# A change to a kernel

A Trainium2 kernel in raw Bass. Each change is traced through the code before it is run; then its result is given, and at the end why.

## The inputs

From the reference program:

~~~python
kernel_name = 'mk_decoder_postln_d1_seqx_r4_8f1ff5'
~~~

The reference program's inputs, by name, type and shape:

~~~text
x: float32 [32, 256, 256]
ctx_1024: float32 [32, 256, 256]
mask_BxS2_bk1: bool [32, 256]
L0_attn_ln1_w: float32 [4, 256]
L0_attn_conv_w: float32 [4, 256, 4]
L0_attn_conv_b: float32 [4, 256]
L0_attn_wi: float32 [4, 4, 64, 64]
L0_attn_wf: float32 [4, 4, 64, 64]
L0_attn_wz: float32 [4, 4, 64, 64]
L0_attn_wo: float32 [4, 4, 64, 64]
L0_attn_rker: float32 [4, 4, 64, 4, 64]
L0_attn_cell_b: float32 [4, 4, 4, 64]
L0_attn_gn_w: float32 [4, 256]
L0_attn_ln2_w: float32 [4, 256]
L0_attn_ff_up: float32 [4, 256, 672]
L0_attn_ff_down: float32 [4, 336, 256]
L0_attn_post_w: float32 [256]
L0_xattn_Wq: float32 [256, 1024]
L0_xattn_Wkv: float32 [256, 2048]
L0_xattn_Wo: float32 [1024, 256]
L0_xattn_bo: float32 [256]
L0_ffn_w_gate: float32 [1024, 256]
L0_ffn_w_up: float32 [1024, 256]
L0_ffn_w_down: float32 [256, 1024]
~~~

## The kernel

This version passes the check below. Parts that the changes do not touch are left out, as marked.

~~~python
# ... lines 1 to 4 stand in the diff
F32 = mybir.dt.float32
F16 = mybir.dt.float16
BF16 = mybir.dt.bfloat16
U8 = mybir.dt.uint8
U32 = mybir.dt.uint32
ACT = mybir.ActivationFunctionType
ALU = mybir.AluOpType
AX_X = mybir.AxisListType.X
P = 128
B, S, D = 32, 256, 256
LAYERS, HEADS, DH, TAPS, UP = 4, 4, 64, 4, 336
HALF = D // P
GATES = 4
T = 8
# ... lines 19 to 29 stand in the diff
FF_SCALE = 64.0
D_MIN = -40.0
GW = LAYERS * HALF * B
EPS = 1e-5
NEVER = -1e30
AHEADS, ADH = 16, 64
INNER = AHEADS * ADH
APAIRS = AHEADS // 2
FF = 1024
KT = S // P
# ... lines 40 to 42 left out
ENGINES, DMA = 4, 16
LOG_EXP = "natural_log_exp_and_others"
def build(nc, a, out):
    x1 = nc.dram_tensor("x1_scratch", [P, HALF, B, SPAN], F32, kind="Internal").ap()
# ... lines 47 to 50 left out
def slstm(nc, ctx, a, x1):
    def sb(name, shape, dt=F32):
        return ctx.enter_context(nc.sbuf_tensor(name, shape, dt))
    def sem(name):
        return ctx.enter_context(nc.semaphore(name))
    bank = ctx.enter_context(nc.psum_tensor("banks", [P, 8, 512], F32))
# ... lines 57 to 69 left out
    mean_all = sb("mean_over_features", [P, P])
    mean_head = sb("mean_over_head", [P, P])
# ... lines 72 to 79 stand in the diff
    xn = sb("normed_with_history", [P, LAYERS, HALF, HIST + TOK])
    xs = sb("convolved", [P, LAYERS, W])
# ... lines 82 to 84 left out
    y = sb("cell_out", [P, LAYERS, HALF, T, B])
    hid = sb("hidden", [UT, UTILES * TOK])
# ... lines 87 to 92 left out
    x_old = sb("x_for_output", [P, W])
    x_new = x_old[:].rearrange("p (h b t) -> p h b t", h=HALF, b=B)
# ... lines 95 to 109 left out
    ff_loaded = sem("feed_forward_loaded")
    const_step = sem("constants_step")
# ... lines 112 to 114 left out
    turn_go, turn_begun = sem("turn_go"), sem("turn_begun")
# ... lines 116 to 119 left out
    x_loaded, x_old_loaded, x_stored, x_copied = tsem("x_loaded"), tsem("x_old_loaded"), tsem("x1_stored"), tsem("x_copied")
# ... lines 121 to 167 left out
    def fed(l):
        return (l + 1) % LAYERS + 1
# ... lines 170 to 176 stand in the diff
        @block.sync
        def _(sp_):
            def x_slot(k):
                return a["x"][bass.ds(k, 1)].rearrange("k p n -> p (k n)")
            for dst, src in loads:
# ... lines 182 to 188 stand in the diff
                sp_.dma_start(wg[r, :, :, :, r], a["gate_w"][s]).then_inc(w_loaded, DMA)
                for l in range(LAYERS):
                    sp_.dma_start(rk_tmp[r, l, 0:GATES * HALF * DH].rearrange(
                        "p (g h o) -> p g h o", g=GATES, h=HALF), a["rker"][s][:, l]).then_inc(rk_loaded, DMA)
            sp_.wait_ge(const_ready, 1)
# ... lines 194 to 200 stand in the diff
                sp_.dma_start(xr_old[:, 0, :], x_slot(k + (XFIRST - 1))).then_inc(x_loaded, DMA)
                sp_.wait_ge(cen1_ready, 1)
                sp_.dma_start(xr[:, 0, :], x_slot(k + (XFIRST + 1))).then_inc(x_loaded, DMA)
                sp_.wait_ge(out_step, OUT_OPS)
                sp_.dma_start(x1[:, :, :, bass.ds(k * T, T)], x_new).then_inc(x_stored, DMA)
                sp_.wait_ge(x_old_loaded, DMA)
                sp_.wait_ge(x_copied, DMA)
                sp_.wait_ge(x_loaded, 2 * DMA)
                sp_.wait_ge(x_stored, DMA)
# ... lines 210 to 218 stand in the diff
            def feature_mean(b, src, l, done):
                for h in range(HALF):
                    mm = nc.tensor.matmul(bank[:, b, 0:TOK], mean_all[:], half(src, l, h), start=h == 0, stop=h == HALF - 1)
                mm.then_inc(done, 1)
# ... lines 223 to 228 left out
            def gate_inputs(n):
# ... lines 230 to 236 left out
                for j, g in enumerate(pair):
                    for h in range(HALF):
                        src = xn[:, l, h, HIST:] if n < LAYERS else half(xs, l, h)
                        mm = nc.tensor.matmul(bank[:, gate_banks(n) + j, h * TOK:(h + 1) * TOK], wg[:, l, g, h, :], src,
# ... lines 241 to 250 left out
            def recurrence(t, b):
                if t == 0 and b == 0:
                    pe.wait_ge(state_reset, RESETS)
                for part in range(3):
                    w, hh = ((rk_hi, h_hi), (rk_lo, h_hi), (rk_hi, h_lo))[part]
# ... lines 256 to 289 left out
            def up(l):
# ... lines 291 to 302 left out
                for j in range(2 * UTILES):
                    for n, (w, x) in enumerate(parts):
                        for h in range(HALF):
                            mm = nc.tensor.matmul(bank[0:UT, up_bank(l) + j // 2, (j % 2) * TOK:(j % 2 + 1) * TOK],
# ... lines 307 to 309 left out
            def down(l):
                pe.wait_ge(hid_lo_done, fed(l))
                parts = ((down_hi, hid_hi), (down_lo, hid_hi), (down_hi, hid_lo))
                for h in range(HALF):
                    for n, (w, x) in enumerate(parts):
                        for j in range(UTILES):
                            mm = nc.tensor.matmul(bank[:, up_bank(l), h * TOK:(h + 1) * TOK], w[:, l, j, h * P:(h + 1) * P],
# ... lines 317 to 329 left out
                pe.wait_ge(out_step, 9)
                feature_mean(OUT_VAR, sq, LAST, var_out)
# ... lines 332 to 338 stand in the diff
                    head_mean(l)
# ... lines 340 to 379 left out
                var1(2)
# ... lines 381 to 387 stand in the diff
            last_mean()
# ... lines 389 to 392 left out
        def _(act):
# ... lines 394 to 408 left out
            def inputs_hi(n):
                l, pair = n % LAYERS, (2, 3) if n < LAYERS else (0, 1)
                act.wait_ge(gates_ready, n + 1)
                for j, g in enumerate(pair):
                    for h in range(HALF):
                        nc.scalar.activation(wx_hi[:, g, l, h].rearrange("p t b -> p (t b)"),
                                             bank[:, gate_banks(n) + j, h * TOK:(h + 1) * TOK], ACT.Identity,
                                             bias=cell_b[:, l, g, h:h + 1]).then_inc(wx_hi_done, 1)
# ... lines 417 to 482 left out
            def out_rstd(v, b, n):
                act.wait_ge(var_out, n)
                log_var(LAST, b, 0, TOK, 0, out_step)
                act.wait_ge(out_step, v)
# ... lines 487 to 493 stand in the diff
                for l in range(2):
# ... lines 495 to 543 left out
                step_sigmoids(7)
# ... lines 545 to 551 stand in the diff
            out_square(1)
# ... lines 553 to 556 left out
        def _(dve):
# ... lines 558 to 683 left out
            def out_norm():
                dve.wait_ge(out_step, 11)
                for h in range(HALF):
                    nc.vector.tensor_tensor(x_new[:, h].rearrange("p b t -> p t b"),
                                            half(cen, LAST, h).rearrange("p (t b) -> p t b", t=T),
                                            rs[:, LAST, 0:TOK].rearrange("p (t b) -> p t b", t=T), ALU.mult).then_inc(out_step, 1)
            nc.vector.memset(wg[:], 0.0).then_inc(w_zeroed, 1)
            dve.wait_ge(ff_loaded, DMA * 2 * LAYERS)
            n = 0
            for part in range(2):
                for l in range(LAYERS):
                    for hi, lo, src in (
# ... lines 696 to 702 stand in the diff
                            nc.vector.scalar_tensor_tensor(out=lo, in0=src, scalar=FF_SCALE, in1=hi, op0=ALU.mult,
                                                           op1=ALU.subtract).then_inc(const_step, 1)
                n += 2 * LAYERS
                dve.wait_ge(const_step, n)
            for buf, v in ((rk_hi, 0.0), (rk_lo, 0.0), (xr, 0.0), (xr_old, 0.0), (xm, 0.0), (x2_hi, 0.0), (x2_lo, 0.0), (xn, 0.0), (xs, 0.0), (y, 0.0), (h_hi, 0.0),
                           (h_lo, 0.0), (cs, 0.5), (ls, 0.0), (mean_all, 1.0 / D), (mean_head, 0.0), (keep, 1.0), (drop, 0.0),
# ... lines 709 to 731 left out
            for part in range(2):
                for l in range(LAYERS):
                    for s in range(2):
# ... lines 735 to 738 left out
                        if part == 0:
                            nc.vector.tensor_copy(hi, src).then_inc(const_step, 1)
                        else:
                            nc.vector.tensor_tensor(lo, src, hi, ALU.subtract).then_inc(const_step, 1)
                n += 2 * LAYERS
# ... lines 744 to 750 stand in the diff
                for l in range(LAYERS):
# ... lines 752 to 802 left out
                norm1(3)
# ... lines 804 to 810 stand in the diff
            residual(3)
# ... lines 812 to 816 left out
        def _(pool):
# ... lines 818 to 840 left out
            def feed_in_lo(l):
                pool.wait_ge(x2_hi_done, l + 1)
                nc.gpsimd.tensor_tensor(x2_lo[:, x2_slot(l), :], cen[:, l, :], x2_hi[:, x2_slot(l), :], ALU.subtract).then_inc(x2_lo_done, 1)
            nc.gpsimd.memset(ones[:], 1.0).then_inc(ones_ready, 1)
            pool.wait_ge(ones_ready, 1)
# ... lines 846 to 852 stand in the diff
                dp = drop[:, bass.ds(k, 1), :].rearrange("p k l -> p (k l)")[:, :, None].broadcast_to([P, LAYERS, GW // LAYERS])
                for buf in (h_hi, h_lo, ls):
                    v = buf[:].rearrange("p (l n) -> p l n", l=LAYERS)
                    nc.gpsimd.tensor_tensor(v, v, kp, ALU.mult).then_inc(state_reset, 1)
# ... lines 857 to 886 left out
                pool.wait_ge(grow_step, GROW_OPS * T)
                pool.sem_inc(turn_done, 1)
def attend_and_feed(nc, ctx, a, x1, out):
    def sb(name, shape, dt=F32):
        return ctx.enter_context(nc.sbuf_tensor(name, shape, dt))
    def sem(name):
        return ctx.enter_context(nc.semaphore(name))
# ... lines 894 to 904 stand in the diff
    w_lo = sb("qkv_weights_lo", [P, 3, HALF, INNER], F16)
    wo = sb("wo", [P, APAIRS, D])
    bo = sb("bo", [P, D])
# ... lines 908 to 915 left out
    mask_words = sb("mask_words", [P, KT * B // 4], U32)
    mask_u8 = mask_words[:].bitcast(U8).rearrange("p (k b) -> p k b", k=KT)
    top = sb("score_top", [P, KT, B])
    onesf = sb("ones_f32", [P, P])
# ... lines 920 to 937 stand in the diff
    x2 = sb("x2", [P, QT, D])
# ... lines 939 to 947 left out
    gate = sb("gate", [P, QT, FF])
    hf = sb("hidden_f32", [P, QT, FF])
    hq = sb("hidden_quant", [P, QT, FF], BF16)
    hqt = sb("hidden_features", [P, QT, FF // P, P], BF16)
    z = sb("x2_plus_ff", [P, QT, D])
    res = sb("result", [P, PER, QT, D])
    w_loaded, const_step, consts, ones_ready, ident_ready = (sem("w2_loaded"), sem("const2_step"), sem("const2_ready"),
# ... lines 955 to 968 stand in the diff
    rstd_step, x2_done, quant_step = psem("rstd_step"), psem("x2_done"), psem("quant_step")
    xqt_ready, xqt_done = psem("xqt_ready"), psem("xqt_done")
    gu_ready, gate_done, h_done, hquant_step = psem("gu_ready"), psem("gate_done"), psem("h_done"), psem("hquant_step")
    hqt_ready, hqt_done = psem("hqt_ready"), psem("hqt_done")
    down_ready, z_done, zmv_done, zrstd_step, res_done = (psem("down_ready"), psem("z_done"), psem("zmv_done"),
                                                          psem("zrstd_step"), psem("res_done"))
    numbers = [s.num for s in pass_sems]
# ... lines 976 to 987 stand in the diff
        def _(sp):
            for dst, src in ((w_tmp[0].rearrange("p (h n) -> p h n", h=HALF), a["wq"]),
                             (w_tmp[1].rearrange("p (h n) -> p h n", h=HALF), a["wkv"][:, :, 0:INNER]),
                             (w_tmp[2].rearrange("p (h n) -> p h n", h=HALF), a["wkv"][:, :, INNER:]), (wo[:], a["wo"]), (bo[:], a["bo"].broadcast_to([P, D])),
# ... lines 992 to 999 left out
            def load_next(nxt, j):
                sp.wait_ge(inputs_used, j + 1)
                sp.dma_start(xb[:, j], x1[:, :, bass.ds(nxt, 1), FIRST:FIRST + S].rearrange(
                    "p h o s -> p h (o s)")).then_inc(in_loaded[j], DMA)
                sp.dma_start(cb[:, j], a["ctx"][:, :, bass.ds(nxt, 1)].rearrange("p h o s -> p h (o s)")).then_inc(in_loaded[j], DMA)
            def store(batch, j):
                for tt in range(QT):
# ... lines 1007 to 1036 stand in the diff
            nc.gpsimd.memset(onesb[:], 1.0).then_inc(ones_ready, 1)
            pool.wait_ge(ones_ready, 2)
# ... lines 1039 to 1041 left out
            def split_inputs(j, step, n):
                for m, src in enumerate((xb, cb)):
# ... lines 1044 to 1066 stand in the diff
        def _(pe):
            def unit(j, u):
# ... lines 1069 to 1081 stand in the diff
                    for i in range(2):
                        for part, (w_, x_) in enumerate(parts):
                            for h in range(HALF):
                                mm = nc.tensor.matmul(bank[:, b, i * S:(i + 1) * S],
                                                      w_[:, m, h, (2 * n + i) * P:(2 * n + i + 1) * P], x_[:, j, src, h, :],
                                                      start=part == 0 and h == 0, stop=part == 2 and h == HALF - 1)
                else:
                    kt, c = n // 2, n % 2
                    for part, (w_, x_) in enumerate(parts):
                        for h in range(HALF):
                            mm = nc.tensor.matmul(bank[:, b, :], x_[:, j, src, h, kt * P:(kt + 1) * P],
                                                  w_[:, m, h, c * 512:(c + 1) * 512], start=part == 0 and h == 0,
                                                  stop=part == 2 and h == HALF - 1)
                mm.then_inc(unit_ready, 1)
            def scores(j, i):
# ... lines 1097 to 1131 stand in the diff
            def residual(j):
                if j > 0:
                    pe.wait_ge(xa_done, QT * j)
                for tt in range(QT):
                    for h in range(HALF):
                        mm = nc.tensor.matmul(out_region(tt)[:, h * P:(h + 1) * P], xb[:, j, h, tt * P:(tt + 1) * P], identf[:],
# ... lines 1138 to 1144 stand in the diff
                if pair == APAIRS - 1:
                    mm.then_inc(att_ready, 1)
            def transpose_x(j):
                for tt in range(QT):
# ... lines 1149 to 1151 left out
                    for h in range(HALF):
                        mm = nc.tensor.transpose(bank[:, FFB + tt, :].bitcast(BF16)[:, h * P:(h + 1) * P],
                                                 xq[:, tt, h * P:(h + 1) * P], identb[:])
                    mm.then_inc(xqt_ready, 1)
            def feed_in(j, r):
# ... lines 1157 to 1161 left out
                for m in range(2):
                    w_ = ff_t[:, m, :].rearrange("p (h n) -> p h n", h=HALF)
                    for h in range(HALF):
                        mm = nc.tensor.matmul(bank[:, FFB + m, :], xqt[:, tt, h, :], w_[:, h, c * 512:(c + 1) * 512],
                                              start=h == 0, stop=h == HALF - 1)
                mm.then_inc(gu_ready, 1)
            def transpose_h(j):
                for tt in range(QT):
                    pe.wait_ge(hquant_step, QUANT * QT * j + (QUANT - 1) * QT + tt + 1)
                    for c in range(FF // P):
                        mm = nc.tensor.transpose(bank[:, FFB + tt, :].bitcast(BF16)[:, c * P:(c + 1) * P],
                                                 hq[:, tt, c * P:(c + 1) * P], identb[:])
                    mm.then_inc(hqt_ready, 1)
            def feed_out(j):
                for tt in range(QT):
                    pe.wait_ge(hqt_done, QT * j + tt + 1)
                    w_ = ff_t[:, 2, :].rearrange("p (c n) -> p c n", c=FF // P)
                    for c in range(FF // P):
                        mm = nc.tensor.matmul(bank[:, FFB + tt, 0:D], hqt[:, tt, c, :], w_[:, c, :], start=c == 0,
# ... lines 1181 to 1189 left out
            with pe.Fori(0, PASSES) as k:
                pe.wait_ge(pass_go, k + 1)
                pe.sem_inc(pass_begun, 1)
                for j in range(PER):
# ... lines 1194 to 1205 left out
                    unit(j, 11)
                    residual(j)
# ... lines 1208 to 1216 stand in the diff
                            feed_out(j)
                        if pair > 0:
                            out_project(j, pair - 1)
                    out_project(j, APAIRS - 1)
                pe.wait_ge(att_ready, PER)
                pe.sem_inc(pass_done, 1)
            pe.wait_ge(pass_go, PASSES + 1)
            pe.sem_inc(pass_begun, 1)
            transpose_x(0)
            for r in range(ROUNDS):
                feed_in(0, r)
            transpose_h(0)
            feed_out(0)
# ... lines 1230 to 1239 stand in the diff
                    nc.scalar.activation(rstd[:, tt, :], mv[:, tt, 1:2], ACT.Ln, bias=eps[:]).then_inc(step, 1)
                for tt in range(QT):
                    act.wait_ge(step, 2 * QT * j + tt + 1)
                    nc.scalar.activation(rstd[:, tt, :], rstd[:, tt, :], ACT.Exp, scale=-0.5).then_inc(step, 1)
# ... lines 1244 to 1248 left out
            def silu(j, r):
                tt, c = r // 2, r % 2
                act.wait_ge(gu_ready, ROUNDS * j + r + 1)
                nc.scalar.activation(gate[:, tt, c * 512:(c + 1) * 512], bank[:, FFB, :], ACT.Silu,
                                     scale=deq[:, tt, 0:1]).then_inc(gate_done, 1)
            def h_features(j):
                for tt in range(QT):
                    act.wait_ge(hqt_ready, QT * j + tt + 1)
                    nc.scalar.activation(hqt[:, tt].rearrange("p c n -> p (c n)"), bank[:, FFB + tt, :].bitcast(BF16),
                                         ACT.Copy).then_inc(hqt_done, 1)
# ... lines 1259 to 1266 stand in the diff
                act.sem_inc(pass_begun, 1)
                nc.scalar.preload_act_table_set(LOG_EXP)
                for j in range(PER):
# ... lines 1270 to 1274 left out
                    for r in range(ROUNDS):
# ... lines 1276 to 1278 left out
                    for u in range(10, UNITS):
                        unit_hi(j, u)
# ... lines 1281 to 1295 stand in the diff
                act.wait_ge(zrstd_step, 2 * PER * QT)
                act.sem_inc(pass_done, 1)
            act.wait_ge(pass_go, PASSES + 1)
            act.sem_inc(pass_begun, 1)
# ... lines 1300 to 1302 left out
            for r in range(ROUNDS):
                silu(0, r)
            nc.scalar.preload_act_table_set(LOG_EXP)
            h_features(0)
            rstds(0, zmv_done, zrstd_step, mv)
# ... lines 1308 to 1318 stand in the diff
                                               scalar=-CLIP / S_SCALE, in1=t_, op0=ALU.max, op1=ALU.min).then_inc(clip_done, 1)
            def mean_var(j, src, src_done, done):
                for tt in range(QT):
                    if src_done is not None:
                        dve.wait_ge(src_done, QT * j + tt + 1)
                    elif j > 0:
# ... lines 1325 to 1362 left out
            def quantise_h(j, stages):
# ... lines 1364 to 1370 stand in the diff
                dve.wait_ge(gate_done, ROUNDS * j + r + 1)
                nc.vector.scalar_tensor_tensor(out=hf[:, tt, c * 512:(c + 1) * 512], in0=bank[:, FFB + 1, :], scalar=deq[:, tt, 1:2],
                                               in1=gate[:, tt, c * 512:(c + 1) * 512], op0=ALU.mult, op1=ALU.mult).then_inc(h_done, 1)
            def fed(j):
                for tt in range(QT):
                    dve.wait_ge(down_ready, QT * j + tt + 1)
# ... lines 1377 to 1384 stand in the diff
            nc.vector.tensor_scalar(top[:], mask_u8, 2 * CLIP / S_SCALE, -CLIP / S_SCALE, ALU.mult, ALU.add).then_inc(const_step, 1)
            for m in range(3):
                hi, lo = (w[:, m].rearrange("p h n -> p (h n)") for w in (w_hi, w_lo))
                nc.vector.tensor_scalar(hi, w_tmp[m], W_SCALE, None, ALU.mult).then_inc(w_split, 1)
                dve.wait_ge(w_split, 2 * m + 1)
                nc.vector.scalar_tensor_tensor(out=lo, in0=w_tmp[m], scalar=W_SCALE, in1=hi, op0=ALU.mult,
# ... lines 1391 to 1398 left out
            nc.vector.tensor_scalar(ff_step[:], ff_mean[:], 1.0 / 127.0, None, ALU.mult).then_inc(ff_op, 1)
            dve.wait_ge(ff_op, 6)
            for m in range(3):
                nc.vector.tensor_scalar(ff_above[:], ff_raw[:, m, :], ff_scale[:, m:m + 1], 0.5, ALU.mult, ALU.is_gt).then_inc(ff_op, 1)
                nc.vector.tensor_scalar(ff_below[:], ff_raw[:, m, :], ff_scale[:, m:m + 1], -0.5, ALU.mult, ALU.is_lt).then_inc(ff_op, 1)
# ... lines 1404 to 1410 stand in the diff
                dve.wait_ge(pass_go, k + 1)
                dve.sem_inc(pass_begun, 1)
                for j in range(PER):
                    mean_var(j, xa, None, mv_done)
                    unit_lo(j, 0)
                    normalise(j, x2, xa, rstd_step, x2_done)
                    quantise_x(j, range(1, 6))
                    unit_lo(j, 1)
                    unit_lo(j, 2)
                    quantise_x(j, range(6, QUANT + 1))
                    for u in range(3, 7):
# ... lines 1422 to 1445 stand in the diff
                dve.sem_inc(pass_done, 1)
            dve.wait_ge(pass_go, PASSES + 1)
            dve.sem_inc(pass_begun, 1)
# ... lines 1449 to 1496 left out
~~~

## The check

Each version is built for the chip and then run in the instruction-level simulator with its race detector on. The run must end, and the outputs must be finite and agree with the reference within bounds. A version can fail by a data race, a semaphore race, a deadlock, NaN or inf, wrong values, a read of memory that it has not written, or a refusal by the build. The simulator fills memory that was never written with NaN and refuses most reads of bytes that still belong to an earlier tile. The race detector takes semaphore waits and drains, with what follows from them, as order. Queue order serves between TensorE's matmuls and transposes, except in the row-tile case below; on another engine it does not order a compute instruction's write after an earlier compute instruction's read, whatever the distance. It also counts as data races, when nothing orders them, two engines on one PSUM bank and 32-partition quadrant, reads included; two matmuls from different row tiles of one tiling mode into one bank and quadrant; and two Pool instructions in which different Q7 cores both read or both write the same 16 partitions, the cores being counted from each operand's start partition. A wait on an engine's compute instruction covers its earlier compute instructions. Most reads of SBUF or PSUM bytes last written under another tensor's name are refused, padding included.

## Change 1, to the kernel above

~~~diff
--- before.py
+++ after.py
@@ -1,4 +1,3 @@
-import math
 from contextlib import ExitStack
 import concourse.bass as bass
 from concourse import mybir
@@ -19,11 +18,11 @@
 CHUNKS = S // T
 TOK = T * B
 W = HALF * TOK
-TURNS = CHUNKS + 2 * LAYERS
+TURHEADS = CHUNKS + 2 * LAYERS
 HIST = (TAPS - 1) * B
 XFIRST = 2 * LAYERS + 1
-XSLOTS = TURNS + XFIRST + 1
-SPAN = (TURNS + 1) * T
+XSLOTS = TURHEADS + XFIRST + 1
+SPAN = (TURHEADS + 1) * T
 FIRST = XFIRST * T
 UT = 112
 UTILES = UP // UT
@@ -72,8 +71,8 @@
     ident = sb("identity", [P, P], F16)
     ones = sb("ones", [P, P], F16)
     eps = sb("eps", [P, 2])
-    keep = sb("keep_state", [P, TURNS + 1, LAYERS])
-    drop = sb("drop_normaliser", [P, TURNS, LAYERS])
+    keep = sb("keep_state", [P, TURHEADS + 1, LAYERS])
+    drop = sb("drop_normaliser", [P, TURHEADS, LAYERS])
     xr = sb("residual", [P, LAYERS + 1, W])
     xr_old = sb("residual_of_last_turn", [P, LAYERS, W])
     xm = sb("after_cell", [P, LAYERS, W])
@@ -170,7 +169,7 @@
     loads = [(ln1, a["ln1"]), (ln2, a["ln2"]), (gn, a["gn_w"]), (conv_w, a["conv_w"]), (conv_b, a["conv_b"]),
              (cell_b, a["cell_b"])]
     rk_tmp = cen
-    UPS, DOWNS = HALF * 2 * UP, UTILES * D
+    UPS, DOWHEADS = HALF * 2 * UP, UTILES * D
     ff_tmp = [sq[:].rearrange("p l n -> p (l n)"), rs[:].rearrange("p l n -> p (l n)"),
               xr[:].rearrange("p l n -> p (l n)"), xn[:].rearrange("p l h n -> p (l h n)")]
     with nc.Block() as block:
@@ -182,7 +181,7 @@
                 sp_.dma_start(dst[:], src).then_inc(w_loaded, DMA)
             for l in range(LAYERS):
                 sp_.dma_start(ff_tmp[l][:, 0:UPS], a["ff_up"][:, l].rearrange("p h n -> p (h n)")).then_inc(ff_loaded, DMA)
-                sp_.dma_start(ff_tmp[l][0:UT, UPS:UPS + DOWNS], a["ff_down"][:, l].rearrange("p j n -> p (j n)")).then_inc(ff_loaded, DMA)
+                sp_.dma_start(ff_tmp[l][0:UT, UPS:UPS + DOWHEADS], a["ff_down"][:, l].rearrange("p j n -> p (j n)")).then_inc(ff_loaded, DMA)
             sp_.wait_ge(w_zeroed, 1)
             for s in range(2):
                 r = slice(DH * s, DH * (s + 1))
@@ -194,7 +193,7 @@
             sp_.dma_start(xr[:, 0, :], a["x"][XFIRST]).then_inc(first_x, DMA)
             sp_.wait_ge(first_x, DMA)
             sp_.sem_inc(turn_go, 1)
-            with sp_.Fori(0, TURNS) as k:
+            with sp_.Fori(0, TURHEADS) as k:
                 sp_.dma_start(x_old[:], x_slot(k)).then_inc(x_old_loaded, DMA)
                 sp_.wait_ge(xm_ready, LAYERS)
                 sp_.dma_start(xr_old[:, 1:, :], xr[:, 1:LAYERS, :]).then_inc(x_copied, DMA)
@@ -210,9 +209,9 @@
                 sp_.wait_ge(turn_done, ENGINES)
                 sp_.sem_clear(turn_range)
                 sp_.sem_inc(turn_go, 1)
-            sp_.dma_start(x_old[:], a["x"][TURNS]).then_inc(x_old_loaded, DMA)
+            sp_.dma_start(x_old[:], a["x"][TURHEADS]).then_inc(x_old_loaded, DMA)
             sp_.wait_ge(out_step, OUT_OPS)
-            sp_.dma_start(x1[:, :, :, TURNS * T:(TURNS + 1) * T], x_new).then_inc(x_stored, DMA)
+            sp_.dma_start(x1[:, :, :, TURHEADS * T:(TURHEADS + 1) * T], x_new).then_inc(x_stored, DMA)
             sp_.wait_ge(x_stored, DMA)
         @block.tensor
         def _(pe):
@@ -332,7 +331,7 @@
             pe.wait_ge(w_loaded, DMA * (len(loads) + 2))
             pe.wait_ge(w_ready, 1)
             pe.wait_ge(tri_ready, 1)
-            with pe.Fori(0, TURNS) as k:
+            with pe.Fori(0, TURHEADS) as k:
                 pe.wait_ge(turn_go, k + 1)
                 pe.sem_inc(turn_begun, 1)
                 for l in range(LAYERS):
@@ -381,7 +380,7 @@
                 var1(3)
                 pe.wait_ge(var1_ready, LAYERS)
                 pe.sem_inc(turn_done, 1)
-            pe.wait_ge(turn_go, TURNS + 1)
+            pe.wait_ge(turn_go, TURHEADS + 1)
             pe.sem_inc(turn_begun, 1)
             up(3)
             down(3)
@@ -487,7 +486,7 @@
                 exp_half(LAST, 0, TOK, out_step)
             act.wait_ge(w_loaded, DMA * (len(loads) + 2))
             act.wait_ge(w_ready, 1)
-            with act.Fori(0, TURNS) as k:
+            with act.Fori(0, TURHEADS) as k:
                 act.wait_ge(turn_go, k + 1)
                 act.sem_inc(turn_begun, 1)
                 nc.scalar.preload_act_table(ACT.Silu)
@@ -545,7 +544,7 @@
                 rstd1(3)
                 act.wait_ge(rs1_ready, LAYERS)
                 act.sem_inc(turn_done, 1)
-            act.wait_ge(turn_go, TURNS + 1)
+            act.wait_ge(turn_go, TURHEADS + 1)
             act.sem_inc(turn_begun, 1)
             gelu(3)
             hidden_hi(3)
@@ -696,7 +695,7 @@
                             (up_hi[:, l].rearrange("p h n -> p (h n)"), up_lo[:, l].rearrange("p h n -> p (h n)"),
                              ff_tmp[l][:, 0:UPS]),
                             (down_hi[:, l].rearrange("p j n -> p (j n)"), down_lo[:, l].rearrange("p j n -> p (j n)"),
-                             ff_tmp[l][0:UT, UPS:UPS + DOWNS])):
+                             ff_tmp[l][0:UT, UPS:UPS + DOWHEADS])):
                         if part == 0:
                             nc.vector.tensor_scalar(hi, src, FF_SCALE, None, ALU.mult).then_inc(const_step, 1)
                         else:
@@ -744,7 +743,7 @@
                 dve.wait_ge(const_step, n)
             dve.sem_inc(w_ready, 1)
             dve.sem_inc(const_ready, 1)
-            with dve.Fori(0, TURNS) as k:
+            with dve.Fori(0, TURHEADS) as k:
                 dve.wait_ge(turn_go, k + 1)
                 dve.sem_inc(turn_begun, 1)
                 convolve(2)
@@ -804,7 +803,7 @@
                 dve.wait_ge(xn_ready, LAYERS * HALF)
                 dve.wait_ge(cell_step, CELL_OPS * T)
                 dve.sem_inc(turn_done, 1)
-            dve.wait_ge(turn_go, TURNS + 1)
+            dve.wait_ge(turn_go, TURHEADS + 1)
             dve.sem_inc(turn_begun, 1)
             hidden(3)
             hidden_lo(3)
@@ -846,7 +845,7 @@
             nc.gpsimd.affine_select(out=ident[:], in_=ones[:], compare_op=ALU.is_equal, fill=0.0, base=0,
                                     pattern=[[1, P]], channel_multiplier=-1).then_inc(tri_ready, 1)
             pool.wait_ge(w_loaded, DMA * (len(loads) + 2))
-            with pool.Fori(0, TURNS) as k:
+            with pool.Fori(0, TURHEADS) as k:
                 pool.wait_ge(turn_go, k + 1)
                 pool.sem_inc(turn_begun, 1)
                 kp = keep[:, bass.ds(k, 1), :].rearrange("p k l -> p (k l)")[:, :, None].broadcast_to([P, LAYERS, GW // LAYERS])
@@ -894,11 +893,12 @@
     PER = 2
     PASSES = B // PER
     QT = S // P
-    NS = APAIRS * KT
-    RING = 4
+    HEADS = 2 * APAIRS
+    RING = 6
     SCORES, UBANKS, OUTB, FFB = 3, 5, 5, 6
-    ROUNDS, UNITS = 4, 12
-    W_SCALE, P_SCALE = 16.0, 256.0
+    QUARTERS, ROUNDS = 4, 4
+    SPLIT, UNITS = 2 * QUARTERS, 3 * QUARTERS
+    W_SCALE = 16.0
     S_SCALE = SCALE / W_SCALE ** 2
     bank = ctx.enter_context(nc.psum_tensor("banks2", [P, 8, 512], F32))
     w_hi = sb("qkv_weights_hi", [P, 3, HALF, INNER], F16)
@@ -920,18 +920,15 @@
     identf = sb("identity_f32", [P, P])
     onesb = sb("ones_bf16", [P, P], BF16)
     identb = sb("identity_bf16", [P, P], BF16)
-    ones16 = sb("ones_f16", [P, ADH], F16)
     eps = sb("eps2", [P, 1])
-    log_scale = sb("log_prob_scale", [P, 1])
     xb = sb("x1_features", [P, PER, HALF, S])
     cb = sb("context_features", [P, PER, HALF, S])
     xc_hi = sb("batch_inputs_hi", [P, PER, 2, HALF, S], F16)
     xc_lo = sb("batch_inputs_lo", [P, PER, 2, HALF, S], F16)
     q_hi, q_lo = sb("q_hi", [P, APAIRS, S], F16), sb("q_lo", [P, APAIRS, S], F16)
     k_hi, k_lo = sb("k_hi", [P, APAIRS, S], F16), sb("k_lo", [P, APAIRS, S], F16)
-    v_hi, v_lo = sb("v_hi", [P, KT, INNER], F16), sb("v_lo", [P, KT, INNER], F16)
+    v = sb("v_tokens_and_ones", [P, KT, HEADS, 2 * ADH])
     pr = sb("scores", [P, RING, 2 * S])
-    p_hi, p_lo = sb("probs_hi", [P, RING, 2 * S], F16), sb("probs_lo", [P, RING, 2 * S], F16)
     den = sb("denominator_log", [P, 2, S])
     ot = sb("attended", [P, APAIRS, S])
     xa = sb("x_plus_attended", [P, QT, D])
@@ -955,14 +952,15 @@
                                                             sem("ones2_ready"), sem("ident2_ready"))
     ff_sums, ff_ready, ff_op = sem("ff_sums_ready"), sem("ff_ready"), sem("ff_op")
     first_loaded, pass_go, pass_begun = sem("first_batches_loaded"), sem("pass_go"), sem("pass_begun")
-    first_split, w_split = sem("first_batch_split"), sem("weights_split")
+    first_split, w_split, out_stored = sem("first_batch_split"), sem("weights_split"), sem("result_stored")
     pass_sems = []
     def psem(name):
         pass_sems.append(sem(name))
         return pass_sems[-1]
     in_loaded = [psem(f"batch_loaded{j}") for j in range(PER)]
-    out_stored, pass_done, in_split = psem("result_stored"), psem("pass_done"), psem("inputs_split")
-    unit_ready, hi_done, lo_done, p_lo_done = psem("unit_ready"), psem("unit_hi_done"), psem("unit_lo_done"), psem("p_lo_done")
+    result_free = psem("result_free")
+    pass_done, in_split = psem("pass_done"), psem("inputs_split")
+    unit_ready, hi_done, lo_done, v_done = psem("unit_ready"), psem("unit_hi_done"), psem("unit_lo_done"), psem("v_done")
     s_ready, clip_done, exp_done = psem("s_ready"), psem("clip_done"), psem("exp_done")
     av_done, den_step, ot_done = psem("av_done"), psem("den_step"), psem("ot_done")
     att_ready, xa_done, mv_done, inputs_used = psem("att_ready"), psem("xa_done"), psem("mv_done"), psem("inputs_used")
@@ -976,12 +974,11 @@
     pass_range = range(numbers[0], numbers[-1] + 1)
     assert numbers == list(pass_range)
     WLOADS = 9
-    w_tmp = [b[:].rearrange("p a n -> p (a n)") for b in (gate, hf, pr)]
+    w_tmp = [gate[:].rearrange("p a n -> p (a n)"), hf[:].rearrange("p a n -> p (a n)"),
+             pr[:, 0:4, :].rearrange("p a n -> p (a n)")]
     def unit_parts(u):
-        n = u % RING
-        if u < 2 * RING:
-            return [b[:, 2 * n:2 * n + 2, :].rearrange("p i s -> p (i s)") for b in ((q_hi, q_lo) if u < RING else (k_hi, k_lo))]
-        return [b[:, n // 2, (n % 2) * 512:(n % 2 + 1) * 512] for b in (v_hi, v_lo)]
+        n = u % QUARTERS
+        return [b[:, 2 * n:2 * n + 2, :].rearrange("p i s -> p (i s)") for b in ((q_hi, q_lo) if u < QUARTERS else (k_hi, k_lo))]
     QUANT = 7
     with nc.Block() as block:
         @block.sync
@@ -1007,30 +1004,37 @@
                     sp.wait_ge(res_done, j * QT + tt + 1)
                     sp.dma_start(out[bass.ds(batch, 1), tt * P:(tt + 1) * P, :].rearrange("o t d -> t (o d)"),
                                  res[:, j, tt]).then_inc(out_stored, DMA)
-            def end_pass(stores):
-                sp.wait_ge(out_stored, stores * QT * DMA)
+            def end_pass():
                 for j in range(PER):
                     sp.wait_ge(in_loaded[j], 2 * DMA)
                 sp.wait_ge(pass_done, ENGINES)
                 sp.sem_clear(pass_range)
                 sp.sem_inc(pass_go, 1)
+            STORE = QT * DMA
+            sp.sem_inc(result_free, 1)
             load_next(PER, 0)
             load_next(PER + 1, 1)
             store(0, 1)
-            end_pass(1)
+            end_pass()
             with sp.Fori(0, PASSES - 2) as k:
                 load_next(k * PER + 2 * PER, 0)
+                sp.wait_ge(out_stored, k * (PER * STORE) + STORE)
+                sp.sem_inc(result_free, 1)
                 store(k * PER + (PER - 1), 0)
                 load_next(k * PER + (2 * PER + 1), 1)
+                sp.wait_ge(out_stored, k * (PER * STORE) + PER * STORE)
                 store(k * PER + PER, 1)
-                end_pass(PER)
+                end_pass()
             load_next(B - PER, 0)
+            sp.wait_ge(out_stored, (B - PER - 1) * STORE)
+            sp.sem_inc(result_free, 1)
             store(B - PER - 1, 0)
             load_next(B - 1, 1)
+            sp.wait_ge(out_stored, (B - PER) * STORE)
             store(B - PER, 1)
-            end_pass(PER)
+            end_pass()
             store(B - 1, 0)
-            sp.wait_ge(out_stored, QT * DMA)
+            sp.wait_ge(out_stored, B * STORE)
         @block.gpsimd
         def _(pool):
             nc.gpsimd.memset(onesf[:], 1.0).then_inc(ones_ready, 1)
@@ -1044,23 +1048,15 @@
                     nc.gpsimd.tensor_copy(xc_hi[:, j, m], src[:, j]).then_inc(step, 1)
                     pool.wait_ge(step, n + 2 * m + 1)
                     nc.gpsimd.tensor_tensor(xc_lo[:, j, m], src[:, j], xc_hi[:, j, m], ALU.subtract).then_inc(step, 1)
-            def probs_lo(j, i):
-                pool.wait_ge(exp_done, 2 * (NS * j + i + 1))
-                nc.gpsimd.tensor_tensor(p_lo[:, i % RING, :], pr[:, i % RING, :], p_hi[:, i % RING, :], ALU.subtract).then_inc(p_lo_done, 1)
             pool.wait_ge(first_loaded, 2 * PER * DMA)
             split_inputs(0, first_split, 0)
             with pool.Fori(0, PASSES) as k:
                 pool.wait_ge(pass_go, k + 1)
                 pool.sem_inc(pass_begun, 1)
                 split_inputs(1, in_split, 0)
-                for i in range(NS):
-                    probs_lo(0, i)
                 pool.wait_ge(unit_ready, UNITS)
                 pool.wait_ge(in_loaded[0], 2 * DMA)
                 split_inputs(0, in_split, 4)
-                for i in range(NS):
-                    probs_lo(1, i)
-                pool.wait_ge(p_lo_done, PER * NS)
                 pool.wait_ge(in_split, 8)
                 pool.sem_inc(pass_done, 1)
         @block.tensor
@@ -1069,13 +1065,15 @@
                 b = u % UBANKS
                 if u == 0 and j > 0:
                     pe.wait_ge(in_split, 4)
-                if u >= UBANKS:
-                    pe.wait_ge(lo_done, UNITS * j + u - UBANKS + 1)
+                if u >= UBANKS + SPLIT:
+                    pe.wait_ge(v_done, 2 * (QUARTERS * j + u - UBANKS - SPLIT + 1))
+                elif u >= UBANKS:
+                    pe.wait_ge(lo_done, SPLIT * j + u - UBANKS + 1)
                 elif j > 0 and u < SCORES:
-                    pe.wait_ge(clip_done, NS * j)
+                    pe.wait_ge(clip_done, HEADS * j)
                 elif j > 0:
-                    pe.wait_ge(ot_done, APAIRS * j)
-                m, n = u // RING, u % RING
+                    pe.wait_ge(ot_done, HEADS * j)
+                m, n = u // QUARTERS, u % QUARTERS
                 src = 0 if m == 0 else 1
                 parts = ((w_hi, xc_hi), (w_lo, xc_hi), (w_hi, xc_lo))
                 if m < 2:
@@ -1097,35 +1095,26 @@
                 pair, hh = i // 2, i % 2
                 r = slice(ADH * hh, ADH * (hh + 1))
                 if i == 0:
-                    pe.wait_ge(lo_done, UNITS * (j + 1))
-                if i >= SCORES:
-                    pe.wait_ge(clip_done, NS * j + i - SCORES + 1)
+                    pe.wait_ge(lo_done, SPLIT * (j + 1))
+                if i < SCORES:
+                    pe.wait_ge(v_done, 2 * QUARTERS * (j + 1) - (2 if i == 0 else 0))
+                else:
+                    pe.wait_ge(clip_done, HEADS * j + i - SCORES + 1)
                 for kt in range(KT):
                     for part, (k_, q_) in enumerate(((k_hi, q_hi), (k_lo, q_hi), (k_hi, q_lo))):
                         mm = nc.tensor.matmul(bank[:, i % SCORES, kt * S:(kt + 1) * S], k_[r, pair, kt * P:(kt + 1) * P],
                                               q_[r, pair, :], start=part == 0, stop=part == 2)
                 mm.then_inc(s_ready, 1)
-            def attend(j, pair):
-                b = SCORES + pair % 2
-                if pair >= 2:
-                    pe.wait_ge(ot_done, APAIRS * j + pair - 1)
-                for low in range(2):
-                    if low:
-                        pe.wait_ge(p_lo_done, NS * j + 2 * pair + 2)
-                    else:
-                        pe.wait_ge(exp_done, 2 * (NS * j + 2 * pair + 1) + 1)
-                    p_ = p_lo if low else p_hi
-                    for kt in range(KT):
-                        for v_ in ((v_hi,) if low else (v_hi, v_lo)):
-                            for hh in range(2):
-                                head = 2 * pair + hh
-                                nc.tensor.matmul(bank[ADH * hh:ADH * (hh + 1), b, 0:S], v_[:, kt, head * ADH:(head + 1) * ADH],
-                                                 p_[:, head % RING, kt * S:(kt + 1) * S], start=low == 0 and kt == 0 and v_ is v_hi,
-                                                 stop=False, skip_group_check=True)
-                        for hh in range(2):
-                            mm = nc.tensor.matmul(bank[ADH * hh:ADH * (hh + 1), b, S:2 * S], ones16[:],
-                                                  p_[:, (2 * pair + hh) % RING, kt * S:(kt + 1) * S], start=False,
-                                                  stop=low == 1 and kt == KT - 1, skip_group_check=True)
+            def attend(j, i):
+                pair, hh = i // 2, i % 2
+                if i == 0:
+                    pe.wait_ge(v_done, 2 * QUARTERS * (j + 1))
+                if pair >= 2 and hh == 0:
+                    pe.wait_ge(ot_done, 2 * (APAIRS * j + pair - 1))
+                pe.wait_ge(exp_done, HEADS * j + i + 1)
+                for kt in range(KT):
+                    mm = nc.tensor.matmul(bank[:, SCORES + pair % 2, hh * S:(hh + 1) * S], v[:, kt, i, :],
+                                          pr[:, i % RING, kt * S:(kt + 1) * S], start=kt == 0, stop=kt == KT - 1)
                 mm.then_inc(av_done, 1)
             def out_region(tt):
                 return bank[:, OUTB, tt * D:(tt + 1) * D]
@@ -1138,7 +1127,7 @@
                                               start=tt == 0 and h == 0, stop=False, skip_group_check=True)
                 mm.then_inc(inputs_used, 1)
             def out_project(j, pair):
-                pe.wait_ge(ot_done, APAIRS * j + pair + 1)
+                pe.wait_ge(ot_done, 2 * (APAIRS * j + pair + 1))
                 for tt in range(QT):
                     mm = nc.tensor.matmul(out_region(tt), ot[:, pair, tt * P:(tt + 1) * P], wo[:, pair, :], start=False,
                                           stop=pair == APAIRS - 1, skip_group_check=True)
@@ -1208,9 +1197,10 @@
                     for i in range(SCORES):
                         scores(j, i)
                     for pair in range(APAIRS):
-                        attend(j, pair)
-                        for i in range(2 * pair + SCORES, min(2 * pair + SCORES + 2, NS)):
-                            scores(j, i)
+                        for i in (2 * pair, 2 * pair + 1):
+                            attend(j, i)
+                            if i + SCORES < HEADS:
+                                scores(j, i + SCORES)
                         if pair == 5:
                             transpose_h(j)
                         if pair == 6:
@@ -1230,10 +1220,8 @@
         @block.scalar
         def _(act):
             def exps(j, i):
-                act.wait_ge(clip_done, NS * j + i + 1)
-                nc.scalar.activation(p_hi[:, i % RING, :], pr[:, i % RING, :], ACT.Exp, scale=S_SCALE, bias=log_scale[:]).then_inc(exp_done, 1)
-                act.wait_ge(exp_done, 2 * (NS * j + i) + 1)
-                nc.scalar.activation(pr[:, i % RING, :], pr[:, i % RING, :], ACT.Exp, scale=S_SCALE, bias=log_scale[:]).then_inc(exp_done, 1)
+                act.wait_ge(clip_done, HEADS * j + i + 1)
+                nc.scalar.activation(pr[:, i % RING, :], pr[:, i % RING, :], ACT.Exp, scale=S_SCALE).then_inc(exp_done, 1)
             def rstds(j, var_done, step, src):
                 for tt in range(QT):
                     act.wait_ge(var_done, 2 * QT * j + QT + tt + 1)
@@ -1259,8 +1247,15 @@
             def unit_hi(j, u):
                 act.wait_ge(unit_ready, UNITS * j + u + 1)
                 if u == 0 and j > 0:
-                    act.wait_ge(av_done, APAIRS * j)
-                nc.scalar.activation(unit_parts(u)[0], bank[:, u % UBANKS, :], ACT.Copy).then_inc(hi_done, 1)
+                    act.wait_ge(av_done, HEADS * j)
+                if u < SPLIT:
+                    nc.scalar.activation(unit_parts(u)[0], bank[:, u % UBANKS, :], ACT.Copy).then_inc(hi_done, 1)
+                else:
+                    kt, c = divmod(u - SPLIT, 2)
+                    pairs = v[:, kt, 8 * c:8 * c + 8, :].rearrange("p (i h) d -> p i (h d)", h=2)
+                    got = bank[:, u % UBANKS, :].rearrange("p (i h d) -> p i h d", h=2, d=ADH)
+                    nc.scalar.activation(pairs[:, :, 0:ADH], got[:, :, 0, :], ACT.Copy).then_inc(v_done, 1)
+                    nc.scalar.activation(pairs[:, :, 3 * ADH:], got[:, :, 1, :], ACT.Copy).then_inc(v_done, 1)
             act.wait_ge(consts, 1)
             with act.Fori(0, PASSES) as k:
                 act.wait_ge(pass_go, k + 1)
@@ -1281,15 +1276,17 @@
                     for i in range(SCORES):
                         exps(j, i)
                     for pair in range(APAIRS):
-                        act.wait_ge(av_done, APAIRS * j + pair + 1)
+                        for i in range(2 * pair + SCORES, min(2 * pair + SCORES + 2, HEADS)):
+                            exps(j, i)
+                        act.wait_ge(av_done, HEADS * j + 2 * pair + 2)
                         if pair >= 2:
-                            act.wait_ge(ot_done, APAIRS * j + pair - 1)
-                        nc.scalar.activation(den[:, pair % 2, :], bank[:, SCORES + pair % 2, S:2 * S], ACT.Ln,
-                                             scale=W_SCALE).then_inc(den_step, 1)
-                        act.wait_ge(den_step, 2 * (APAIRS * j + pair) + 1)
+                            act.wait_ge(ot_done, 2 * (APAIRS * j + pair - 1))
+                        for hh in range(2):
+                            nc.scalar.activation(den[ADH * hh:ADH * (hh + 1), pair % 2, :],
+                                                 bank[ADH * (1 - hh):ADH * (2 - hh), SCORES + pair % 2, hh * S:(hh + 1) * S], ACT.Ln,
+                                                 scale=W_SCALE).then_inc(den_step, 1)
+                        act.wait_ge(den_step, 3 * (APAIRS * j + pair) + 2)
                         nc.scalar.activation(den[:, pair % 2, :], den[:, pair % 2, :], ACT.Exp, scale=-1.0).then_inc(den_step, 1)
-                        for i in range(2 * pair + SCORES, min(2 * pair + SCORES + 2, NS)):
-                            exps(j, i)
                         if pair == 5:
                             h_features(j)
                     rstds(j, zmv_done, zrstd_step, mv)
@@ -1308,11 +1305,11 @@
         @block.vector
         def _(dve):
             def clip(j, i, k):
-                dve.wait_ge(s_ready, NS * j + i + 1)
+                dve.wait_ge(s_ready, HEADS * j + i + 1)
                 if i >= RING:
-                    dve.wait_ge(av_done, APAIRS * j + (i - RING) // KT + 1)
+                    dve.wait_ge(av_done, HEADS * j + i - RING + 1)
                 elif j > 0:
-                    dve.wait_ge(av_done, APAIRS * j)
+                    dve.wait_ge(av_done, HEADS * j)
                 t_ = top[:, :, bass.ds(k * PER + j, 1)].broadcast_to([P, KT, S])
                 nc.vector.scalar_tensor_tensor(out=pr[:, i % RING, :].rearrange("p (k s) -> p k s", k=KT),
                                                in0=bank[:, i % SCORES, :].rearrange("p (k s) -> p k s", k=KT),
@@ -1364,7 +1361,7 @@
                 quantise(j, stages, hf, gate, hq, (h_done, ROUNDS // QT), hquant_step, 2, 3)
             def unit_lo(j, u):
                 hi, lo = unit_parts(u)
-                dve.wait_ge(hi_done, UNITS * j + u + 1)
+                dve.wait_ge(hi_done, SPLIT * j + u + 1)
                 nc.vector.tensor_tensor(lo, bank[:, u % UBANKS, :], hi, ALU.subtract).then_inc(lo_done, 1)
             def gated(j, r):
                 tt, c = r // 2, r % 2
@@ -1377,8 +1374,7 @@
                     nc.vector.scalar_tensor_tensor(out=z[:, tt, :], in0=bank[:, FFB + tt, 0:D], scalar=deq[:, tt, 2:3],
                                                    in1=x2[:, tt, :], op0=ALU.mult, op1=ALU.add).then_inc(z_done, 1)
                 mean_var(j, z, z_done, zmv_done)
-            nc.vector.memset(ones16[:], 1.0).then_inc(const_step, 1)
-            nc.vector.memset(log_scale[:], math.log(P_SCALE)).then_inc(const_step, 1)
+            nc.vector.memset(v[:], 1.0).then_inc(const_step, 1)
             nc.vector.memset(eps[:], EPS).then_inc(const_step, 1)
             nc.vector.memset(xa[:], 0.0).then_inc(const_step, 1)
             dve.wait_ge(w_loaded, DMA * WLOADS)
@@ -1404,7 +1400,7 @@
                 dve.wait_ge(ff_op, 8 + 3 * m)
                 nc.vector.tensor_tensor(ff_t[:, m, :], ff_above[:], ff_below[:], ALU.subtract).then_inc(ff_op, 1)
                 dve.wait_ge(ff_op, 9 + 3 * m)
-            dve.wait_ge(const_step, 5)
+            dve.wait_ge(const_step, 4)
             dve.sem_inc(ff_ready, 1)
             dve.sem_inc(consts, 2)
             with dve.Fori(0, PASSES) as k:
@@ -1422,24 +1418,28 @@
                         unit_lo(j, u)
                     for r in range(ROUNDS):
                         gated(j, r)
-                        unit_lo(j, 7 + r)
-                    unit_lo(j, 11)
+                        if r == 0:
+                            unit_lo(j, SPLIT - 1)
                     for i in range(SCORES):
                         clip(j, i, k)
                     for pair in range(APAIRS):
-                        if 2 * pair + SCORES < NS:
+                        if 2 * pair + SCORES < HEADS:
                             clip(j, 2 * pair + SCORES, k)
-                        dve.wait_ge(den_step, 2 * (APAIRS * j + pair) + 2)
-                        nc.vector.tensor_tensor(ot[:, pair, :], bank[:, SCORES + pair % 2, 0:S], den[:, pair % 2, :],
-                                                ALU.mult).then_inc(ot_done, 1)
-                        if 2 * pair + SCORES + 1 < NS:
+                        if 2 * pair + SCORES + 1 < HEADS:
                             clip(j, 2 * pair + SCORES + 1, k)
+                        dve.wait_ge(den_step, 3 * (APAIRS * j + pair) + 3)
+                        for hh in range(2):
+                            part = slice(ADH * hh, ADH * (hh + 1))
+                            nc.vector.tensor_tensor(ot[part, pair, :], bank[part, SCORES + pair % 2, hh * S:(hh + 1) * S],
+                                                    den[part, pair % 2, :], ALU.mult).then_inc(ot_done, 1)
                         if pair < 4:
                             quantise_h(j, ((1,), (2, 3, 4, 5), (6,), (7,))[pair])
                     fed(j)
                     dve.wait_ge(att_ready, j + 1)
                     for tt in range(QT):
                         nc.vector.tensor_tensor(xa[:, tt, :], bank[:, OUTB, tt * D:(tt + 1) * D], bo[:], ALU.add).then_inc(xa_done, 1)
+                    if j == PER - 1:
+                        dve.wait_ge(result_free, 1)
                     normalise(j, res[:, j], z, zrstd_step, res_done)
                 dve.wait_ge(res_done, PER * QT)
                 dve.wait_ge(xa_done, PER * QT)
~~~

### Trace

1. Hunks in order:
- `import math` goes.
- `TURNS` becomes `TURHEADS` and `DOWNS` becomes `DOWHEADS` throughout `slstm`.
- Constants: `NS` becomes `HEADS` = 16, `RING` goes 4 to 6, `QUARTERS` = 4, `SPLIT` = 8, `UNITS` = 12, and `P_SCALE` goes.
- Buffers: `ones16`, `log_scale`, `v_hi/v_lo` and `p_hi/p_lo` go. fp32 `v` [P,2,16,128] comes, and `pr` has 6 slots.
- Semaphores: `out_stored` leaves the cleared range, `result_free` and `v_done` join it, and `p_lo_done` goes.
- `w_tmp[2]` is `pr[:, 0:4]`; `unit_parts` covers q and k only.
- Sync: cumulative `out_stored` waits.
- Pool: `probs_lo` goes.
- PE: unit, scores, attend and out_project waits; attend is per head in banks 3 and 4.
- ACT: one exp per head, v copies, `Ln` on crossed partition halves.
- DVE: clip waits, two `ot` products, const count 4, `result_free` wait.

2. Renames. Every printed use of both names changes together, with the same values: `CHUNKS + 2 * LAYERS` = 40 and `UTILES * D` = 768. `math` served only the removed `log_scale` memset among the printed lines. Nothing changes in `slstm`.

3. Space. Added: `v` 2*16*128*4 = 16384 bytes and `pr` 2*512*4 = 4096, so 20480. Removed: `v_hi/v_lo` 8192, `p_hi/p_lo` 8192, `ones16` 128, `log_scale` 4, so 16516. Net growth is 3964 bytes per partition. Several declarations are left out, so the total cannot be formed.

4. Is v laid out right? PE unit 8 has m=2, n=0, kt=0, c=0; unit 11 has kt=1, c=1. ACT uses `divmod(u - SPLIT, 2)`: (0,0), (0,1), (1,0), (1,1), which agrees. `pairs` is [P,4,256]. Columns 0:64 are the even head's first half and 192:256 the odd head's second half. `got[:, :, 0, :]` and `got[:, :, 1, :]` are the even and odd heads, [P,4,64] on both sides. The other 64 columns of each head keep the 1.0 of `memset(v[:], 1.0)`. The memset is covered by `dve.wait_ge(const_step, 4)` (v, eps, xa, top = 4), then `consts`, which ACT waits for. PE gets it through `v_done`.

5. Is attend's arithmetic right? Even head: output partitions 0:64 hold the weighted sum and 64:128 the denominator, columns 0:256. Odd head: 0:64 hold the denominator and 64:128 the sum, columns 256:512. `Ln` for hh=0 reads `bank[64:128, ..., 0:S]` into `den[0:64]`; hh=1 reads `bank[0:64, ..., S:2S]` into `den[64:128]`. DVE multiplies partitions 0:64 with columns 0:S, and 64:128 with S:2S. Values carry factor 16 from the weights, and `scale=W_SCALE` puts 16 in the denominator, so they cancel. The old 256 stood in both and is gone from both.

6. Does head 2p+1's `start=kt == 0` damage head 2p? It clears has_written bits over the bank, not data, as the Trainium skill's PSUM page states. Head 2p's group ended with its kt=1 matmul, so nothing more is added there.

7. Operands. fp32 stationary [128,128] by fp32 moving [128,256] gives 256 columns in one bank, and `wo`/`ot` is already an fp32 matmul. The `Ln` starts at partition 64 on input and 0 on output, both quadrant starts, equal counts. The skill's VectorE page models different input and output quadrants; for ScalarE it states no prohibition, leaving a small doubt. The DVE products have one PSUM and one SBUF input on the same partitions.

8. Unit banks, j=0. Unit 5 (bank 0) waits lo_done 1; unit 8 (bank 3) waits 4; unit 11 (bank 1) waits 7, which is unit 6. Each is the previous user of its bank. The branch `u >= UBANKS + SPLIT` needs u ≥ 13 and never fires, and no v bank is reused inside the units. For j=1, units 0 to 2 wait clip_done 16 and units 3, 4 wait ot_done 16, which eight pairs of two increments supply.

9. Score banks. `scores(0)` reuses bank 0 of unit 10 and waits v_done 8(j+1)-2 = 6, which covers units 8, 9, 10. `scores(1)` waits 8, covering unit 11 in bank 1. Bank 2 held unit 7, covered by lo_done 8. Later `scores(i)` waits clip i-3, which also orders its opposite row tile. `attend(j,0)` waits all of v_done, so banks 3 and 4 are free of units 8 and 9.

10. Attend banks. Pair 2 waits ot_done 2, both products of pair 0; pair 7 waits 12, through pair 5. ACT reads a bank only after `av_done` 2p+2, and DVE after den_step 3p+3, so PE, ACT and DVE never meet in a bank. `Exp` waits 3p+2, both `Ln`s. Reuse of `den` for p ≥ 2 has the ot_done wait. For j=1, pairs 0 and 1, is it unordered? PE took ot_done 16 before unit 3, and ACT waits that unit's `unit_ready`, so it closes.

11. `pr` ring. Clip 6 writes slot 0 and waits av_done 1; clip 15 writes slot 3 and waits 10, which is head 9 with 9%6 = 3. For j=1, clips 0 to 5 wait 16. `exps` runs in place after its clip, and attend waits exp_done i+1. Slots 4 and 5 are filled by clips 4 and 5 before any read; `w_tmp[2]` is still 2048 elements.

12. Overwriting v, q, k at j=1: ACT's unit 0 waits av_done 16, after all scores and attends of j=0.

13. Deadlock? DVE pair 0 runs clips 3, 4. Clip 4 needs scores 4, behind attend 1, which needs exp 1, issued before ACT's pair loop. Pair p: clip 2p+4 needs attend 2p+1, hence exp 2p+1, issued by ACT in pair p-1. Its ring wait is av_done 2p-1, met already. ACT's exps precede its `av_done` wait and need only those clips. PE's `out_project(p-1)` needs ot of p-1, whose Ln follows exps 2p+1 and 2p+2, and scores 2p+2 lies in pair p-1. Pair 7 has no clips or exps on either side. `transpose_h` at pair 5 needs stages finished by DVE in pair 3; ACT's `h_features` comes after its pair 5 work. No cycle is found.

14. DVE unit_lo: 0 to 6, then `gated(0)`, then 7, the former order. hi_done now counts 8 per j and DVE asks 8j+u+1. PE and ACT interleaving is partly left out, but the new waits ask no later DVE work than the old.

15. Pool. Overwriting `xc[:, 0]` still waits `unit_ready` 12. in_split reaches 8. Reuse of input slot 1 by `load_next` is ordered through PE's wait on in_split 4 before `inputs_used`, so no removed wait was needed there.

16. Stores: STORE = 32. Pass 0 issues one. Trip k=0: wait 32 (all issued), `result_free`, store slot 0, wait 64, store slot 1. Trip 7: 480 (15 stores), then 512 (16). Trip 13: 864 (27), then 896 (28), and 29 are issued after it. Tail: 29*32, 30*32, finally 32*32 = 1024. Every wait asks for all issued increments, so no partial mix meets it. Slot 0 is complete before `end_pass`, so DVE's next j=0 write, the epilogue's included, is safe. Slot 1 is guarded by `dve.wait_ge(result_free, 1)`.

17. Can `result_free` or `v_done` race with the clear? SP increments and clears `result_free`; DVE's wait precedes its pass_done. PE consumes v_done 16 before pass_done. SP gives `result_free` before waiting for that pass's results, so there is no cycle. `exp_done`, `av_done`, `den_step` and `ot_done` end at 32, 32, 48, 32, each awaited in full.

18. Weighing. No fault was found. The riskiest new access is the write of `res[:, 1]` while the previous pass's store may be in flight, closed by `sp.wait_ge(out_stored, k * (PER * STORE) + STORE)` before `sp.sem_inc(result_free, 1)`. Remaining doubts are the partition-crossed `Ln` and the hidden space total. The forecast is a pass.

Verdict before the run: it passes the check (chance of passing: 88 in 100).

### Result

The version passed the check.

## Why change 1 passed

A near version failed with a data race:

~~~text
PsumBankConflict: PSUM bank conflict (core 0): Activation READ(banks2) and the earlier PE WRITE(banks2) both use PSUM bank 3, partitions 64-95, and nothing orders them: the earlier instruction is PE instruction #44075 and engine Activation is only synchronized with PE instructions through #44067.
Prior Instruction I-2827 :  PE Matmult out=[dt.float32@banks2_set+1792:[[4096, 128], [1, 256]]] in=[dt.float32@scores_set+768:[[3072, 128], [1, 256]], dt.float32@v_tokens_and_ones_set+2176:[[4096, 128], [1, 128]]] start_tensor_calc=False stop_tensor_calc=True tile_size=(128, 128) tile_position=(0, 0)  update:S[av_done]++1
[cut]
~~~

From that version to this one:

~~~diff
--- before.py
+++ after.py
@@ -1277,13 +1277,13 @@
                         exps(j, i)
                     for pair in range(APAIRS):
+                        for i in range(2 * pair + SCORES, min(2 * pair + SCORES + 2, HEADS)):
+                            exps(j, i)
+                        act.wait_ge(av_done, HEADS * j + 2 * pair + 2)
+                        if pair >= 2:
+                            act.wait_ge(ot_done, 2 * (APAIRS * j + pair - 1))
                         for hh in range(2):
-                            act.wait_ge(av_done, HEADS * j + 2 * pair + hh + 1)
-                            if pair >= 2 and hh == 0:
-                                act.wait_ge(ot_done, 2 * (APAIRS * j + pair - 1))
                             nc.scalar.activation(den[ADH * hh:ADH * (hh + 1), pair % 2, :],
                                                  bank[ADH * (1 - hh):ADH * (2 - hh), SCORES + pair % 2, hh * S:(hh + 1) * S], ACT.Ln,
                                                  scale=W_SCALE).then_inc(den_step, 1)
-                            if 2 * pair + hh + SCORES < HEADS:
-                                exps(j, 2 * pair + hh + SCORES)
                         act.wait_ge(den_step, 3 * (APAIRS * j + pair) + 2)
                         nc.scalar.activation(den[:, pair % 2, :], den[:, pair % 2, :], ACT.Exp, scale=-1.0).then_inc(den_step, 1)
~~~

The easiest place to break is banks 3 and 4. `attend` now puts both heads of a pair in one bank, columns `hh * S:(hh + 1) * S`, each over 128 partitions. When head 2p is complete, head 2p+1 still writes the same bank and the same quadrants.

`act.wait_ge(av_done, HEADS * j + 2 * pair + 2)` before either `Ln` holds ACT back until both heads are done.

The near version waited for `HEADS * j + 2 * pair + hh + 1`, so its hh=0 `Ln` needed only the even head. The message's PE write fits the odd head of pair 0: offset 1792 = 3*512 + 256 is bank 3, columns from 256; `v` offset 2176 = 2048 + 128 is kt=1, head 1; scores offset 768 = 512 + 256 is slot 1, kt=1. ACT was ordered only through PE #44067, while the write is #44075. The ACT operand is cut; the read on partitions 64-95 is likely the hh=0 `Ln` of `bank[64:128, ...]`, columns 0:256.

The columns are disjoint, yet the rule goes by bank and 32-partition quadrant. The message states it, and the Trainium skill's PSUM page measures such overlaps as hardware errors. DVE is behind the same wait through `den_step` 3p+3, and PE's reuse of the bank is behind `ot_done`.

The trace in hindsight. The forecast was right. Step 10 decided it: "ACT reads a bank only after `av_done` 2p+2" is exactly the line the near version lacked. Step 18 ranked the `res[:, 1]` write as riskiest; the near run points to the shared bank instead, though step 10 had closed it. The recount agrees on 3964 bytes of growth, ring wait 10 for clip 15, `den_step` 48 and the final 32*32 = 1024. The pass settles, for build and simulator, the partition-crossed `Ln` of step 7 and the hidden space total of step 3. Steps 3 and 14 rested partly on left-out lines. Behaviour on a chip is not run.

To carry over. When a change puts two matmul outputs into different columns of one PSUM bank on the same 32-partition quadrants, check that every read of the first half by another engine waits for the last matmul of the second half as well, or that the second half's matmuls wait for that read, since order is needed per bank and 32-partition quadrant.
